# A change to a kernel

A Trainium2 kernel in raw Bass. Each change is traced through the code before it is run; then its result is given, and at the end why.

## The inputs

From the reference program:

~~~python
kernel_name = 'mk_cond_resid_d4_seqx_r4_c012d0'
~~~

The reference program's inputs, by name, type and shape:

~~~text
x: float32 [64, 64, 512]
itok_B_0_15: int32 [64]
itok_B_0_6: int32 [64]
itok_Bx257_0_4111: int32 [64, 257]
itok_B_37_3939: int32 [64]
itok_B_0_7: int32 [64]
fside_8xS_0: float32 [8, 64]
L0_cond_W: float32 [16, 512, 512]
L0_cond_b: float32 [16, 512]
L1_cond_W: float32 [512, 512]
L1_cond_A: float32 [8, 16, 512]
L1_cond_Bm: float32 [8, 512, 16]
L1_cond_scalings: float32 [8]
L2_cond_Wq: float32 [512, 512]
L2_cond_Wk: float32 [256, 512]
L2_cond_Wv: float32 [256, 512]
L2_cond_Wo: float32 [512, 512]
L2_cond_q_norm_scale: float32 [64]
L2_cond_k_norm_scale: float32 [64]
L2_cond_k_blocks: float32 [4112, 4, 16, 64]
L2_cond_v_blocks: float32 [4112, 4, 16, 64]
L3_cond_weights: float32 [8, 64, 64]
~~~

## The kernel

This version passes the check below. Parts that the changes do not touch are left out, as marked.

~~~python
import concourse.bass as bass
from concourse import mybir
from contextlib import ExitStack
F32 = mybir.dt.float32
F32R = mybir.dt.float32r
I32 = mybir.dt.int32
ALU = mybir.AluOpType
ACT = mybir.ActivationFunctionType
AX = mybir.AxisListType
NB, T, D = 64, 64, 512
P = 128
DC = D // P
NP = NB // 2
NE, NA, RANK, NS = 16, 8, 16, 8
H, G, HD = 8, 4, 64
GP = G // 2
BLK, NSLOT, NBLK = 16, 257, 4112
WIN = 256
NK = WIN + T
KVD = 2 * G * HD
WSLOT = (WIN + T) // BLK + 1
WHALF = (WSLOT + 1) // 2
NWIN = 254
RUNS = T // BLK + 1
NRUN = NB * RUNS
REAL_COLS = (0, 12, 12 + RUNS * BLK, 12 + RUNS * BLK + NRUN, 13 + RUNS * BLK + NRUN)
REALS = REAL_COLS[4] + 2 * HD
PREP_STEP = NP - 22
MERGE_PARTS = 4
ROW_STEP = NP - 5
EPS = 1e-6
NONE = 60000
BIG = float(2.0 ** 100)
NEGLEN = WIN + WSLOT * BLK
BITS = 9
PAIR = 2
ROWLEN = NK + 2 ** BITS
KV_SLOTS = 8
KV_AHEAD = 2
KV_EARLY = 4
PACE = 3
PV_INCS = 1
WARM, WARM_X, WARM_T, WARM_Q, WARM_KEYS = 9, 6, 6, 24, 26
OWN = P
BANK = 512
# ... lines 46 to 50 left out
def build(nc, a):
    ctx = ExitStack()
    with ctx:
        def sb(name, shape, dt=F32, scope=ctx):
            return scope.enter_context(nc.sbuf_tensor(name, shape, dt))
        def sem(name):
            return ctx.enter_context(nc.semaphore(name))
        old_pairs = a["kvrows"].rearrange("(q r) n -> q (r n)", r=PAIR)
        new_rows = nc.dram_tensor("new_rows", (NB * T, KVD), F32).ap()
        x2_dram = nc.dram_tensor("x2_dram", (NP, P, D), F32).ap()
        q_dram = nc.dram_tensor("q_dram", (NB, P, GP * P), F32).ap()
        writer = nc.dram_tensor("writer", (NBLK, BLK), I32).ap()
        tok_dram = nc.dram_tensor("tok_dram", (NB, RUNS * BLK), F32).ap()
        blk_dram = nc.dram_tensor("blk_dram", (NB, RUNS), F32).ap()
        ident = sb("ident", [P, P])
        iota = sb("iota", [P, WIN])
        gains = sb("gains", [P, 2, 4, 32])
        reals = sb("reals", [P, REALS])
        fcols, mrow, run_row, scaling = (reals[:, c0:c1] for c0, c1 in zip(REAL_COLS, REAL_COLS[1:]))
        gain_in = reals[:, REAL_COLS[4]:].rearrange("p (w d) -> p w d", w=2)
        numbers = sb("numbers", [P, 1 + 2 * NB], I32)
        own_len, kvl_row, ad_row = numbers[:, 0:1], numbers[:, 1:1 + NB], numbers[:, 1 + NB:]
# ... lines 73 to 97 left out
        rows = [sb(f"rows{i}", [P, ROWLEN]) for i in range(2)]
# ... lines 99 to 140 left out
        row_sum = sb("row_sum", [P, 2, G])
        recip = sb("recip", [P, 2, G])
        pt = sb("pt", [P, 2, 2, 2, P])
        pt2 = sb("pt2", [P, 2, P])
        ot_hi, ot_lo = (sb(n, [P, 2, DC, P], F32R) for n in ("ot_hi", "ot_lo"))
        x2_in, x3, x4 = x_in, bias_in, x1
        bd = sb("bd", [P, 2, P])
        sbias = sb("sbias", [P, 2, 1])
        banks = ctx.enter_context(nc.psum_tensor("banks", [P, 8 * BANK], F32))
        ps = [banks[:, BANK * i:BANK * (i + 1)] for i in range(8)]
        ps_l0, ps_t2, ps_t3, ps_t1, ps_q, ps_kv, ps_la, ps_l1 = ps
        ps_s = [banks[:, n:n + NK] for n in S0]
        ps_kt, ps_pt, ps_pt2, ps_x = ps[3], ps[4:6], ps[6][:, 0:GP * P], ps[7]
        ps_o = ps[6][:, GP * P:2 * GP * P]
        ps_last, ps_mix = ps[0:2], ps[2:4]
        ld_ids, ld_small, ld_ident, ld_la, ld_w1, ld_lb, ld_wq, ld_wkv, ld_late, ld_wo = (sem(n) for n in (
            "ld_ids", "ld_small", "ld_ident", "ld_la", "ld_w1", "ld_lb", "ld_wq", "ld_wkv", "ld_late", "ld_wo"))
        cols_i, win_idx_ready, win_loaded = sem("cols_i"), sem("win_idx_ready"), sem("win_loaded")
        dv = sem("dv")
        pool_set, gains_ready = sem("pool_set"), sem("gains_ready")
        runs_stored, runs_loaded, none_stored = sem("runs_stored"), sem("runs_loaded"), sem("none_stored")
# ... lines 162 to 167 left out
        l0_done, t1_done, la_done, h_done = sem("l0_done"), sem("t1_done"), sem("la_done"), sem("h_done")
        t2_done, qkv_done, t3_done = sem("t2_done"), sem("qkv_done"), sem("t3_done")
# ... lines 170 to 182 left out
        ld_pair = [sem(f"ld_pair{i}") for i in range(2)]
        g_old = [sem(f"g_old{i}") for i in range(KV_SLOTS)]
        g_new = [sem(f"g_new{i}") for i in range(KV_SLOTS)]
        s_shared, s_done, kt_done, pt_done, pv_done = sem("s_shared"), sem("s_done"), sem("kt_done"), sem("pt_done"), sem("pv_done")
        wo_done, l3_done = sem("wo_done"), sem("l3_done")
        ld_mask = sem("ld_mask")
        mask_ready, sm_ready, recip_ready = sem("mask_ready"), sem("sm_ready"), sem("recip_ready")
        pt0_ready, pt1_ready, pt2_ready, ot_ready = sem("pt0_ready"), sem("pt1_ready"), sem("pt2_ready"), sem("ot_ready")
        x3_ready, x4_ready = sem("x3_ready"), sem("x4_ready")
        e_ready, kt_ready, prob_ready = sem("e_ready"), sem("kt_ready"), sem("prob_ready")
        st_out = [sem(f"st_out{i}") for i in range(2)]
        SMALL_DMAS = 2
        IN_DMAS = 5
        TOK_PARTS = 4
        PAIR_DMAS = 5
        def loop(eng, step, slots, first, end, last):
            for n in range(first):
                step(n, n // slots, n % slots)
            with eng.Fori(first // slots, last // slots) as j:
                for s in range(slots):
                    step(j * slots + s, j, s)
            for n in range(last, end):
                step(n, n // slots, n % slots)
        COLUMN_PARTS, WHOLE = ((0, D // 2), (D // 2, D)), ((0, D),)
        def is_last(pair):
            return isinstance(pair, int) and pair == NP - 1
        def on(n, lag, count):
            return not isinstance(n, int) or 0 <= n - lag < count
        def wait(eng, semaphore, value):
            if not isinstance(value, int) or value > 0:
                eng.wait_ge(semaphore, value)
        waits_passed = {"pool": sem("pool_waits_passed"), "dve": sem("dve_waits_passed")}
        def wait_alone(eng, name, semaphore, value):
            wait(eng, semaphore, value)
            if not isinstance(value, int):
                eng.sem_inc(waits_passed[name], 1)
        block = ctx.enter_context(nc.Block())
        @block.sync
        def _(sp):
# ... lines 222 to 302 left out
            sp.dma_start(wo_stage, a["wo"]).then_inc(ld_wo, 16)
            for k in range(NP, NP + 4):
                phase_one(k, k // 2, k % 2)
            for s in range(2):
                sp.wait_ge(st_q[s], (NP // 2 - s) * 16)
                sp.wait_ge(st_x2[s], NP // 2 * 16)
            sp.wait_ge(pool_set, 3)
            for s in range(2):
                sp.dma_start(mask[:, s, 0:T], a["own"]).then_inc(ld_mask, 16)
                sp.dma_start(mask[:, s, NK:], a["own"]).then_inc(ld_mask, 16)
            def load_queries(b, s):
                wait(sp, s_done, b * G - 3 * G if not isinstance(b, int) or b >= 4 else 0)
                if isinstance(b, int) and b == NB - 2:
                    sp.wait_ge(st_q[1], NP // 2 * 16)
                sp.dma_start(q_in[:, s, :, :].rearrange("p g m -> p (g m)"),
                             q_dram[bass.ds(b, 1)].rearrange("o p n -> (o p) n")).then_inc(ld_q[s], 16)
            for b in range(2):
                load_queries(b, b)
            def phase_two(b, j, s):
                if on(b, -2, NB):
                    load_queries(b + 2, (s + 2) % 4)
                if s % 2 == 0 and on(b, 6, NB):
                    k, t = (b // 2 if isinstance(b, int) else j * 2 + s // 2) - 3, 1 - s // 2
                    for i, (n0, n1) in enumerate(COLUMN_PARTS if is_last(k) else WHOLE):
                        sp.wait_ge(x4_ready, k + 1 + i)
                        sp.dma_start(a["out"][bass.ds(k, 1), :, n0:n1].rearrange("o p d -> (o p) d"), x4[:, t, n0:n1]).then_inc(st_out[t], 16)
                if s % 2 == 0 and on(b, 2, NB):
                    k, t = (b // 2 if isinstance(b, int) else j * 2 + s // 2) - 1, 1 - s // 2
                    wait(sp, x4_ready, k - 1)
                    sp.dma_start(x2_in[:, t, :], x2_dram[bass.ds(k, 1)].rearrange("o p d -> (o p) d")).then_inc(ld_pair[t], 16)
                    for h in range(2):
                        u = sp.value_load(ids_sb[0:1, 1, bass.ds(k * 2 + h, 1)], min_val=0, max_val=NS - 1)
                        sp.dma_start(bd[T * h:T * h + T, t, T * h:T * h + T],
                                     a["w3"][bass.ds(u, 1)].rearrange("o c d -> (o c) d")).then_inc(ld_pair[t], 16)
                        sp.dma_start(sbias[T * h:T * h + T, t, :],
                                     a["b3"][bass.ds(u, 1)].rearrange("o d n -> (o d) n")).then_inc(ld_pair[t], 16)
            loop(sp, phase_two, 4, 8, NB + 6, NB - 4)
            for t in range(2):
                sp.wait_ge(st_out[t], (NP // 2 + (len(COLUMN_PARTS) - 1 if t == (NP - 1) % 2 else 0)) * 16)
                sp.wait_ge(st_kv[t], NP // 2 * 16)
            sp.wait_ge(writer_stored, 48)
            sp.wait_ge(none_stored, 16)
        @block.gpsimd
        def _(pool):
            nc.gpsimd.memset(none_i[:, :], NONE).then_inc(pool_set, 1)
            nc.gpsimd.memset(neg_half[:, :], -0.5).then_inc(pool_set, 1)
            pool.wait_ge(win_idx_ready, 1)
            for w in range(2):
                pool.indirect_dma_start(out=win_i[:, w, :], out_offset=None, in_=a["windows"],
                                        in_offset=bass.IndirectOffsetOnAxis(ap=icol[:, 4 + w:5 + w], axis=0)).then_inc(win_loaded, 16)
            def store_writers():
                pool.wait_ge(none_stored, 16)
                pool.wait_ge(merged_ready, 1)
                for m in range(3):
                    n = P if m < 2 else NB
                    pool.indirect_dma_start(out=writer, out_offset=bass.IndirectOffsetOnAxis(ap=wr_idx[0:n, m:m + 1], axis=0),
                                            in_=merged_i[0:n, m, :], in_offset=None,
                                            bounds_check=NBLK - 1, oob_is_err=False).then_inc(writer_stored, 16)
            def load_writers(w0, w1):
                pool.wait_ge(writer_stored, 48)
                pool.wait_ge(cols_i, 1)
                for w in range(w0, min(w1, WHALF)):
                    pool.indirect_dma_start(out=table_i[:, w, :], out_offset=None, in_=writer,
                                            in_offset=bass.IndirectOffsetOnAxis(ap=win_both[:, w:w + 1], axis=0)).then_inc(
                                                table_loaded, 16)
            def sum_x_bias(k, j, s):
                pool.wait_ge(ld_in[s], IN_DMAS * 16 * (j + 1) - (2 * 16 if isinstance(s, int) and s == 0 else 0))
                nc.gpsimd.tensor_tensor(xb[:, s, :], x_in[:, s, :], bias_in[:, s, :], ALU.add).then_inc(xb_ready, 1)
            SIDE = {PREP_STEP + 3 * MERGE_PARTS: store_writers}
# ... lines 372 to 403 left out
            def gather_old(b):
                s = b % KV_SLOTS
                if b >= KV_SLOTS:
                    pool.wait_ge(pv_done, PV_INCS * (b - KV_SLOTS + 1))
                if s == ROT0 // (3 * KVD) and b < KV_SLOTS:
                    pool.wait_ge(q_last, 1)
                n = b - KV_AHEAD - PACE + 1
                if n >= 0:
                    pool.wait_ge(s_done, G * n + 2)
                pool.indirect_dma_start(out=kv[:, s, 0:PAIR, :].rearrange("p c n -> p (c n)"), out_offset=None, in_=old_pairs,
                                        in_offset=bass.IndirectOffsetOnAxis(ap=idx[:, b, 0:1], axis=0)).then_inc(g_old[s], 16)
            def gather_first():
                pool.wait_ge(idx_ready, 1)
                pool.wait_ge(l0_done, NP)
                for b in range(KV_EARLY):
                    gather_old(b)
            SIDE[NP - 1] = gather_first
            loop(pool, phase_one, 2, 4, NP + 1, PREP_STEP)
            def last_pow(g0, g1, count):
                t = (NP - 1) % 2
                pool.wait_ge(ss_ready, count)
                nc.gpsimd.tensor_tensor(rms[:, t, g0:g1], ss[:, t, g0:g1], neg_half[:, g0:g1], ALU.pow).then_inc(rms_ready, 1)
            last_pow(8, 12, NP)
            pool.wait_ge(h_done, NP)
            pool.wait_ge(qkv_done, NP)
            nc.gpsimd.memset(bd[:, :, :], 0.0).then_inc(pool_set, 1)
            last_pow(0, 8, NP + 1)
            pool.wait_ge(rot_ready, NP - 1)
            pool.wait_ge(tab_ready, NP)
            def gather_new(b):
                s = b % KV_SLOTS
                n = b - PACE
# ... lines 436 to 439 left out
                pool.indirect_dma_start(out=kv[0:OWN, s, 2, :], out_offset=None, in_=new_rows,
                                        in_offset=bass.IndirectOffsetOnAxis(ap=idx[0:OWN, b, 3:4], axis=0)).then_inc(g_new[s], 16)
                pool.wait_ge(g_old[s], 16 * (b // KV_SLOTS + 1))
                for c in range(2):
# ... lines 444 to 460 left out
        def _(pe):
            def keep_warm(count):
                for _ in range(count):
                    nc.tensor.transpose(ps_l0[:, 0:P], ident[:, :], ident[:, :])
            def warm_up(count):
                for _ in range(count):
                    nc.tensor.matmul(ps_l1[:, 0:P], none_i[:, 0:P].bitcast(F32), none_i[:, P:2 * P].bitcast(F32), start=True, stop=True)
# ... lines 468 to 487 left out
            def transpose_x2(k, r):
                pe.wait_ge(x2_ready, k)
                wait(pe, x2lo_ready, k - 1)
                for c in range(DC):
                    last = nc.tensor.transpose(ps_t2[:, c * P:(c + 1) * P], x2[:, r, c * P:(c + 1) * P], ident[:, :])
                last.then_inc(t2_done, 1)
# ... lines 494 to 529 left out
            def transpose_queries(k, s):
                if isinstance(k, int) and k == NP + 1:
                    pe.wait_ge(q_last, 1)
                else:
                    pe.wait_ge(rot_ready, k - 1)
                wait(pe, qt_ready, k - 2)
                for c in range(DC):
                    last = nc.tensor.transpose(ps_t3[:, c * P:(c + 1) * P], q_rot[:, s, c * P:(c + 1) * P], ident[:, :])
                last.then_inc(t3_done, 1)
# ... lines 539 to 604 left out
            def transpose_keys(b, j, s, p):
                if p == 0:
                    pe.wait_ge(g_old[s], 16 * (j + 1))
                    pe.wait_ge(g_new[s], 48 * (j + 1))
                wait(pe, kt_ready, 2 * b + p)
                for c in range(2):
                    nc.tensor.transpose(ps_kt[:, T + c * P:T + (c + 1) * P], kv[:, s, c, p * P:(p + 1) * P], ident[:, :])
                last = nc.tensor.transpose(own_kt, kv[:, s, 2, p * P:(p + 1) * P], ident[:, :])
                last.then_inc(kt_done, 1)
# ... lines 614 to 616 left out
            def phase_two(b, j, s):
# ... lines 618 to 621 left out
                def scores():
                    pe.wait_ge(ld_q[s % 4], 16 * (j * 2 + s // 4 + 1))
                    wait(pe, sm_ready, G * b)
                    pe.wait_ge(kt_ready, 2 * b + 2)
                    def piece(g, n0, n1):
                        r0, k0 = HD * (g % 2), T * (1 - g % 2)
                        return nc.tensor.matmul(banks[:, S0[g] + n0:S0[g] + n1], q_in[r0:r0 + HD, s % 4, g // 2, :],
                                                kt[r0:r0 + HD, s % 2, g // 2, k0 + n0:k0 + n1], start=True, stop=True)
# ... lines 630 to 632 left out
                    piece(3, P, NK)
                    piece(2, 0, BANK - NK).then_inc(s_done, 1)
                    pe.wait_ge(s_shared, b + 1)
                    piece(3, 0, P).then_inc(s_done, 1)
                def transpose_probs():
                    pe.wait_ge(prob_ready, G * b)
                    wait(pe, pt2_ready, b - 1)
                    wait(pe, ot_ready, b - 1)
                    for p in range(GP):
                        last = nc.tensor.transpose(ps_pt2[:, p * P:(p + 1) * P], prob[:, r % 2, (5 * p + 2) * P:(5 * p + 3) * P], ident[:, :])
                    last.then_inc(pt_done, 1)
                    for p, copied in ((0, pt0_ready), (1, pt1_ready)):
                        wait(pe, copied, b - 1)
                        for q in range(2):
                            for c in range(2):
                                last = nc.tensor.transpose(ps_pt[p][:, (q * 2 + c) * P:(q * 2 + c + 1) * P],
                                                           prob[:, r % 2, (5 * p + 3 * q + c) * P:(5 * p + 3 * q + c + 1) * P], ident[:, :])
                        last.then_inc(pt_done, 1)
                def values():
                    pe.wait_ge(pt0_ready, b)
                    pe.wait_ge(pt1_ready, b)
                    pe.wait_ge(pt2_ready, b)
                    wait(pe, ot_ready, b - 1)
                    for p in range(GP):
                        for c in range(2):
                            for q in range(2):
                                v0 = G * HD + (2 * p + q) * HD
                                nc.tensor.matmul(ps_o[HD * q:HD * q + HD, p * P:(p + 1) * P], kv[:, r, c, v0:v0 + HD], pt[:, p, q, c, :],
                                                 start=(c == 0 and p == 0), stop=False, skip_group_check=True)
                    for p in range(GP):
                        for q in range(2):
                            v0 = G * HD + (2 * p + q) * HD
                            last = nc.tensor.matmul(ps_o[HD * q:HD * q + HD, p * P:(p + 1) * P], kv[T * q:T * q + T, r, 2, v0:v0 + HD],
                                                    pt2[T * q:T * q + T, p, :], start=False, stop=(p == GP - 1), skip_group_check=True)
                    last.then_inc(pv_done, 1)
                def project(chunks, out, n0=0, n1=D):
                    for c in chunks:
                        for n, (o_part, w_part) in enumerate(((ot_hi, wo_hi), (ot_hi, wo_lo), (ot_lo, wo_hi))):
                            last = nc.tensor.matmul(out[:, n0:n1], o_part[:, pair_s, c, :], w_part[:, c, n0:n1],
                                                    start=(c == 0 and n == 0), stop=(c == DC - 1 and n == 2))
                    return last
# ... lines 674 to 678 left out
                if second_half and not behind_probs and not is_last(pair):
                    project(range(DC // 2, DC), ps_x).then_inc(wo_done, 1)
                if on(b, 1, NB):
                    transpose_probs()
                if second_half and behind_probs:
                    project(range(DC // 2, DC), ps_x).then_inc(wo_done, 1)
                if on(b, -1, NB):
                    transpose_keys(b + 1, j + (s == KV_SLOTS - 1), (s + 1) % KV_SLOTS, 1)
                if first_half:
                    pe.wait_ge(ot_ready, 2 * pair + 2)
                    if isinstance(b, int) and b == 3:
                        pe.wait_ge(wo_hi_ready, 1)
                        pe.wait_ge(wo_lo_ready, DC)
                    if is_last(pair):
                        for i, (n0, n1) in enumerate(COLUMN_PARTS):
                            project(range(DC), ps_last[i], n0, n1).then_inc(wo_done, 1)
                    else:
                        wait(pe, x4_ready, pair)
                        project(range(DC // 2), ps_x)
                if behind_probs:
                    values()
                if second_half:
                    pe.wait_ge(ld_pair[pair_s], PAIR_DMAS * 16 * (j * 2 + s // 4))
                    for i, (n0, n1) in enumerate(COLUMN_PARTS if is_last(pair) else WHOLE):
                        pe.wait_ge(x3_ready, pair + 1 + i)
                        nc.tensor.matmul((ps_mix[i] if is_last(pair) else ps_x)[:, n0:n1], bd[:, pair_s, :], x3[:, pair_s, n0:n1],
                                         start=True, stop=True).then_inc(l3_done, 1)
                if on(b, 1, NB) and not behind_probs:
                    values()
            loop(pe, phase_two, KV_SLOTS, KV_SLOTS, NB + 3, NB - KV_SLOTS)
        @block.scalar
        def _(act):
            act.dma_start(numbers[:, :], a["numbers"]).then_inc(ld_small, 16)
            act.dma_start(reals[:, :], a["reals"]).then_inc(ld_small, 16)
            act.wait_ge(ld_w1, 16)
            nc.scalar.activation(w1_hi[:, :, :], w1_stage, ACT.Copy).then_inc(w_hi_ready, 1)
            def copy_queries(k, j, s):
                act.wait_ge(t3_done, k - 1)
                wait(act, st_q[s], 16 * j - 16)
                nc.scalar.activation(q_t[:, s, :, :, :], ps_t3[:, :].rearrange("p (c h t) -> p h c t", c=DC, h=2),
                                     ACT.Copy).then_inc(qt_ready, 1)
            def store_queries(k, s):
                act.wait_ge(qt_ready, k - 1)
                act.dma_start(q_dram[bass.ds(k * 2 - 4, 2)].rearrange("h p n -> p h n"),
                              q_t[:, s, :, :, :].rearrange("p h c t -> p h (c t)")).then_inc(st_q[s], 16)
            def phase_one(k, j, s):
                r = 1 - s
                if on(k, 1, NP):
                    act.wait_ge(t2_done, k)
                    wait(act, qkv_done, k - 1)
                    nc.scalar.activation(x2t_hi[:, :, :].rearrange("p c t -> p (c t)"), ps_t2[:, :], ACT.Copy).then_inc(x2hi_ready, 1)
                if on(k, 2, NP) and not (isinstance(k, int) and k == NP):
# ... lines 731 to 763 left out
            act.wait_ge(h_done, NP)
            act.wait_ge(qkv_done, NP)
            nc.scalar.activation(wo_hi[:, :, :], wo_stage, ACT.Copy).then_inc(wo_hi_ready, 1)
            phase_one(NP + 1, (NP + 1) // 2, (NP + 1) % 2)
            def copy_keys(b, s, p):
                act.wait_ge(kt_done, 2 * b + p + 1)
                wait(act, s_done, G * b - G if not isinstance(b, int) or b >= 2 else 0)
                nc.scalar.activation(kt[:, s % 2, p, :], ps_kt[:, 0:T + NK], ACT.Copy).then_inc(kt_ready, 1)
            for p in range(GP):
                copy_keys(0, 0, p)
            def phase_two(b, j, s):
                def exps(g):
                    act.wait_ge(sm_ready, G * b + g + 1)
                    wait(act, pt_done, 3 * b - 3)
                    nc.scalar.activation(prob[:, s % 2, g * NK:(g + 1) * NK], sm[:, s % 2, g, :], ACT.Exp, bias=neg_max[:, s % 2, g:g + 1],
                                         scale=-1.0, accum_out=row_sum[:, s % 2, g:g + 1]).then_inc(e_ready, 1)
                def copy_second():
                    act.wait_ge(pt_done, 3 * b)
                    wait(act, pv_done, b - 1)
                    nc.scalar.activation(pt[:, 1, :, :, :].rearrange("p q c t -> p (q c t)"), ps_pt[1][:, :], ACT.Copy).then_inc(pt1_ready, 1)
                def copy_own():
                    act.wait_ge(pt_done, 3 * b - 2)
                    nc.scalar.activation(pt2[:, :, :].rearrange("p q t -> p (q t)"), ps_pt2[:, 0:GP * P], ACT.Copy).then_inc(pt2_ready, 1)
                if on(b, -1, NB):
                    copy_keys(b + 1, s + 1, 0)
                ramp = isinstance(b, int) and b < 4
                early = 1 if s % 2 == 1 or ramp else G
                if on(b, 0, NB):
                    for g in range(early):
                        exps(g)
# ... lines 794 to 803 left out
                if on(b, 1, NB):
                    pair = (b - 1) // 2 if isinstance(b, int) else j * 2 + (s - 1) // 2
                    h = (s - 1) % 2
                    act.wait_ge(pv_done, b)
                    wait(act, wo_done, pair - 1)
                    nc.scalar.activation(ot_hi[:, ((s - 1) % 4) // 2, :, T * h:T * h + T],
                                         ps_o[:, 0:2 * P].rearrange("p (c t) -> p c t", c=2 * GP), ACT.Copy).then_inc(othi_ready, 1)
            loop(act, phase_two, 4, 4, NB + 1, NB - 4)
        @block.vector
        def _(dve):
            chain = [0]
            def link(ins):
                chain[0] += 1
                ins.then_inc(dv, 1)
                dve.wait_ge(dv, chain[0])
            V = nc.vector
# ... lines 820 to 825 left out
            link(V.tensor_tensor(icol[:, 4:5], icol[:, 3:4], fcols[:, BROW:BROW + 1], ALU.add))
            V.tensor_tensor(icol[:, 5:6], icol[:, 6:7], fcols[:, BROW:BROW + 1], ALU.add).then_inc(win_idx_ready, 1)
            link(V.tensor_scalar(scol[:, 1:2], own_len, float(WIN), None, ALU.is_ge))
            link(V.tensor_tensor(scol[:, 2:3], scol[:, 1:2], icol[:, 1:2], ALU.mult))
# ... lines 830 to 853 left out
            def take_tables():
                dve.wait_ge(win_loaded, 32)
                link(V.tensor_copy(win_f[:, :, :], win_i[:, :, :]))
                link(V.tensor_copy(win_both[NB:P, :], win_i[NB:P, 0, 0:WHALF]))
                link(V.tensor_copy(win_both[0:NB, 0:WSLOT - WHALF], win_i[0:NB, 0, WHALF:]))
                link(V.tensor_copy(win_both[0:NB, WSLOT - WHALF:], win_i[0:NB, 0, WSLOT - 1:]))
                V.tensor_copy(scol[:, 5:6], scol[:, 3:4]).then_inc(cols_i, 1)
                for m in range(3):
                    for h in range(2 if m < 2 else 1):
                        link(V.tensor_copy(run_col[T * h:T * h + T, m:m + 1], win_f[T * h:T * h + T, 1, 2 * m + h:2 * m + h + 1]))
            def merge_runs(m, part):
                n = P if m < 2 else NB
                if part == 0:
                    dve.wait_ge(runs_loaded, (1 + TOK_PARTS) * 16)
                    count_later(m, n)
                for o in range(BLK * part // MERGE_PARTS, BLK * (part + 1) // MERGE_PARTS):
                    link(V.tensor_tensor_reduce(later[0:n, :], same[0:n, m, :], tok_row[0:n, :, o], 1.0, 0.0, ALU.mult, ALU.max,
                                                accum_out=merged[0:n, m, o:o + 1]))
                if part == MERGE_PARTS - 1:
                    name_writers(m, n)
            def count_later(m, n):
                link(V.tensor_scalar(same[0:n, m, :], blk_row[0:n, :], run_col[0:n, m:m + 1], None, ALU.is_equal))
                link(V.scalar_tensor_tensor(later[0:n, :], run_row[0:n, :], fcols[0:n, R0 + m:R0 + m + 1], same[0:n, m, :],
                                            ALU.is_gt, ALU.mult, accum_out=cnt[0:n, m:m + 1]))
            def name_writers(m, n):
                link(V.scalar_tensor_tensor(wr_idx[0:n, m:m + 1], cnt[0:n, m:m + 1], 8192.0, run_col[0:n, m:m + 1], ALU.mult, ALU.add))
                link(V.tensor_scalar(merged2[0:n, m, :], merged[0:n, m, :], 0.0, NONE + 1.0, ALU.is_equal, ALU.mult))
                link(V.scalar_tensor_tensor(merged_i[0:n, m, :], merged[0:n, m, :], -1.0, merged2[0:n, m, :], ALU.add, ALU.add))
                if m == 2:
                    V.tensor_copy(scol[:, 6:7], scol[:, 3:4]).then_inc(merged_ready, 1)
            def make_rows():
                link(V.memset(rows[0][:, NEGLEN:], 0.0))
                link(V.tensor_scalar(win_f[:, 0, :], win_f[:, 0, :], float(BLK), None, ALU.mult))
                link(V.tensor_tensor(rows[0][0:NB, WIN:NEGLEN].rearrange("p (w o) -> p w o", o=BLK),
                                     win_f[0:NB, 0, :].unsqueeze(2).to_broadcast([NB, WSLOT, BLK]),
                                     mrow[0:NB, 0:BLK].unsqueeze(1).to_broadcast([NB, WSLOT, BLK]), ALU.add))
                dve.wait_ge(table_loaded, 16 * WHALF)
                link(V.tensor_copy(rows[0][NB:P, WIN:WIN + WHALF * BLK], table_i[NB:P, :, :].rearrange("p w o -> p (w o)")))
                link(V.tensor_copy(rows[0][NB:P, WIN + WHALF * BLK:NEGLEN],
                                   table_i[0:NB, 0:WSLOT - WHALF, :].rearrange("p w o -> p (w o)")))
                link(V.tensor_copy(rows[0][:, 0:WIN], rows[0][:, WIN:WIN + 1].to_broadcast([P, WIN])))
            def shift_rows(part):
                for i in range(3 * part, min(3 * part + 3, BITS - 1)):
                    n = BITS - 1 - i
                    size = NK + 2 ** n - 1
                    src, dst = rows[i % 2], rows[(i + 1) % 2]
                    link(V.tensor_tensor(shifted[:, 0:size], src[:, 2 ** n:2 ** n + size], src[:, 0:size], ALU.subtract))
                    link(V.scalar_tensor_tensor(dst[:, 0:size], shifted[:, 0:size], bits[:, n:n + 1], src[:, 0:size], ALU.mult, ALU.add))
                if part == 2:
                    link(V.tensor_tensor(shifted[:, 0:T], rows[0][:, WIN - 1:NK - 1], rows[0][:, WIN:NK], ALU.subtract))
                    link(V.scalar_tensor_tensor(rows[0][:, NK:NK + T], shifted[:, 0:T], bits[:, 0:1], rows[0][:, WIN:NK], ALU.mult, ALU.add))
                    V.tensor_copy(rows[0][:, WIN:NK], rows[0][:, NK:NK + T]).then_inc(rows_ready, 1)
            def take_indices():
                dve.wait_ge(idx_t, 1)
                tview = ps_la[:, P:].rearrange("p (c w b) -> p c w b", c=3, w=2)
                V.tensor_scalar(idx[:, :, 0], tview[:, 0, 0, :], 1.0 / PAIR, None, ALU.mult)
                for c in range(PAIR):
                    V.tensor_copy(idx[:, :, 1 + c], tview[:, c, 1, :])
                V.tensor_copy(idx[:, :, 3], tview[:, 2, 1, :]).then_inc(idx_ready, 1)
# ... lines 913 to 937 left out
            SIDE = {2: take_tables, ROW_STEP: make_rows, NP - 1: take_indices}
# ... lines 939 to 943 left out
            def add_x1(k, s):
                dve.wait_ge(l0_done, k + 1)
                dve.wait_ge(xb_ready, k + 1)
                wait(dve, t1_done, k - 1)
                wait(dve, x2_ready, k - 1)
                V.tensor_tensor(x1[:, s, :], ps_l0[:, :], xb[:, s, :], ALU.add).then_inc(x1_ready, 1)
            def split_x2(k):
                dve.wait_ge(x2hi_ready, k)
                V.tensor_tensor(x2t_lo[:, :, :].rearrange("p c t -> p (c t)"), ps_t2[:, :],
                                x2t_hi[:, :, :].rearrange("p c t -> p (c t)").bitcast(F32), ALU.subtract).then_inc(x2lo_ready, 1)
            def split_inputs(i):
                dve.wait_ge(w_hi_ready, 2 + i)
                V.tensor_tensor(wqkv_lo[:, :, D * i:D * i + D], wqkv_stage[:, :, D * i:D * i + D],
                                wqkv_hi[:, :, D * i:D * i + D].bitcast(F32), ALU.subtract).then_inc(wqkv_lo_ready, 1)
            def phase_one(k, j, s):
# ... lines 959 to 983 left out
                elif on(k, 1, NP):
# ... lines 985 to 991 left out
                    for w, src, g0, n in ((0, ps_q, 0, 8), (1, ps_kv, 8, 4)):
# ... lines 993 to 997 left out
                        last = V.tensor_tensor(rot_b[:, g0:g0 + n, 32:64], u[:, :, 0:32], t[:, 3, :].unsqueeze(1).to_broadcast([P, n, 32]),
                                               ALU.mult)
                    last.then_inc(ab_ready, 1)
                if on(k, 0, NP):
                    dve.wait_ge(h_done, k + 1)
                    wait(dve, t2_done, k - 1)
                    wait(dve, st_x2[s], 16 * j)
                    V.tensor_tensor(x2[:, s, :], ps_l1[:, :], x1[:, s, :], ALU.add).then_inc(x2_ready, 1)
            loop(dve, phase_one, 2, 4, NP + 2, PREP_STEP)
            def make_mask(b, s):
                wait(dve, sm_ready, G * b - G)
                V.tensor_copy(mask[:, s % 2, NK - 1:NK], beyond[:, bass.ds(b, 1)])
                V.tensor_scalar(mask[:, s % 2, T:NK - 1], iota[:, 0:WIN - 1], first_key[:, bass.ds(b, 1)], BIG,
                                ALU.is_lt, ALU.mult).then_inc(mask_ready, 1)
            dve.wait_ge(wo_hi_ready, 1)
            for c in range(DC):
                V.tensor_tensor(wo_lo[:, c, :], wo_stage[:, c, :], wo_hi[:, c, :].bitcast(F32), ALU.subtract).then_inc(wo_lo_ready, 1)
            dve.wait_ge(ld_late, 16)
            dve.wait_ge(ld_mask, 4 * 16)
            make_mask(0, 0)
            def phase_two(b, j, s):
                def copy_first():
                    dve.wait_ge(pt_done, 3 * b - 1)
                    wait(dve, pv_done, b - 1)
                    V.tensor_copy(pt[:, 0, :, :, :].rearrange("p q c t -> p (q c t)"), ps_pt[0][:, :]).then_inc(pt0_ready, 1)
                def split_outputs():
                    dve.wait_ge(othi_ready, b)
                    h, t = (s - 1) % 2, ((s - 1) % 4) // 2
                    V.tensor_tensor(ot_lo[:, t, :, T * h:T * h + T], ps_o[:, 0:2 * P].rearrange("p (c t) -> p c t", c=2 * GP),
                                    ot_hi[:, t, :, T * h:T * h + T].bitcast(F32), ALU.subtract).then_inc(ot_ready, 1)
                added, finished = s % 2 == 0 and on(b, 4, NB), s % 2 == 1 and on(b, 5, NB)
                pair, pair_s = (b // 2 if isinstance(b, int) else j * 2 + s // 2) - 2, s // 2
                def masked(g):
                    dve.wait_ge(s_done, G * b + G)
                    wait_alone(dve, "dve", e_ready, G * b + g - 2 * G + 1)
                    k0 = T * (1 - g % 2)
                    V.tensor_tensor_reduce(sm[:, s % 2, g, :], ps_s[g], mask[:, s % 2, k0:k0 + NK], 1.0, 3.0e38,
                                           ALU.add, ALU.min, accum_out=neg_max[:, s % 2, g:g + 1]).then_inc(sm_ready, 1)
                if on(b, 0, NB):
                    dve.wait_ge(mask_ready, b + 1)
                    masked(0)
                if finished:
                    wait(dve, st_out[pair_s], 16 * (j - 1))
                    for i, (n0, n1) in enumerate(COLUMN_PARTS if is_last(pair) else WHOLE):
                        dve.wait_ge(l3_done, pair + 1 + i)
                        dve.wait_ge(x3_ready, pair + 1 + i)
                        V.scalar_tensor_tensor(x4[:, pair_s, n0:n1], (ps_mix[i] if is_last(pair) else ps_x)[:, n0:n1], sbias[:, pair_s, 0:1],
                                               x3[:, pair_s, n0:n1], ALU.add, ALU.add).then_inc(x4_ready, 1)
                if on(b, 0, NB):
                    masked(1)
                if s % 2 == 1 and on(b, 1, NB):
                    copy_first()
                if on(b, 0, NB):
                    masked(2)
                    masked(3)
                if added:
                    dve.wait_ge(ld_pair[pair_s], PAIR_DMAS * 16 * j)
                    for i, (n0, n1) in enumerate(COLUMN_PARTS if is_last(pair) else WHOLE):
                        dve.wait_ge(wo_done, pair + 1 + i)
                        V.tensor_tensor(x3[:, pair_s, n0:n1], (ps_last[i] if is_last(pair) else ps_x)[:, n0:n1], x2_in[:, pair_s, n0:n1],
                                        ALU.add).then_inc(x3_ready, 1)
                if s % 2 == 0 and on(b, 1, NB):
                    copy_first()
                if on(b, 0, NB):
                    dve.wait_ge(e_ready, G * b + G)
                    wait(dve, prob_ready, G * b - G)
                    V.reciprocal(recip[:, s % 2, :], row_sum[:, s % 2, :]).then_inc(recip_ready, 1)
                    dve.wait_ge(recip_ready, b + 1)
                    for g in range(G):
                        V.tensor_scalar(prob[:, s % 2, g * NK:(g + 1) * NK], prob[:, s % 2, g * NK:(g + 1) * NK], recip[:, s % 2, g:g + 1], None,
                                        ALU.mult).then_inc(prob_ready, 1)
                if on(b, -1, NB):
                    make_mask(b + 1, s + 1)
                if on(b, 1, NB):
                    split_outputs()
            loop(dve, phase_two, 4, 8, NB + 4, NB - 4)
def kernel(x, itok_B_0_15, itok_B_0_6, itok_Bx257_0_4111, itok_B_37_3939, itok_B_0_7, fside_8xS_0, L0_cond_W, L0_cond_b,
           L1_cond_W, L1_cond_A, L1_cond_Bm, L1_cond_scalings, L2_cond_Wq, L2_cond_Wk, L2_cond_Wv, L2_cond_Wo,
           L2_cond_q_norm_scale, L2_cond_k_norm_scale, L2_cond_k_blocks, L2_cond_v_blocks, L3_cond_weights):
    import numpy as np
    import concourse.bacc as bacc
    from concourse.bass_utils import run_bass_kernel_spmd
    A = np.ascontiguousarray
# ... lines 1081 to 1121 left out
    arrays.update({
# ... lines 1123 to 1129 left out
        "numbers": A(np.concatenate([np.tile(kvl, 2)[:, None], np.broadcast_to(kvl, (P, NB)),
# ... lines 1131 to 1137 left out
    aps = {n: nc.dram_tensor("in_" + n, v.shape, mybir.dt.from_np(v.dtype), kind="ExternalInput").ap() for n, v in arrays.items()}
    aps["out"] = nc.dram_tensor("out", (NP, P, D), F32, kind="ExternalOutput").ap()
# ... lines 1140 to 1143 left out
~~~

## The check

Each version is built for the chip and then run in the instruction-level simulator with its race detector on. The run must end, and the outputs must be finite and agree with the reference within bounds. A version can fail by a data race, a semaphore race, a deadlock, NaN or inf, wrong values, a read of memory that it has not written, or a refusal by the build. The simulator fills memory that was never written with NaN and refuses most reads of bytes that still belong to an earlier tile.

## Change 1, to the kernel above

~~~diff
--- before.py
+++ after.py
@@ -63,6 +63,7 @@
         tok_dram = nc.dram_tensor("tok_dram", (NB, RUNS * BLK), F32).ap()
         blk_dram = nc.dram_tensor("blk_dram", (NB, RUNS), F32).ap()
         ident = sb("ident", [P, P])
+        eyes = sb("eyes", [P, T])
         iota = sb("iota", [P, WIN])
         gains = sb("gains", [P, 2, 4, 32])
         reals = sb("reals", [P, REALS])
@@ -144,15 +145,16 @@
         pt2 = sb("pt2", [P, 2, P])
         ot_hi, ot_lo = (sb(n, [P, 2, DC, P], F32R) for n in ("ot_hi", "ot_lo"))
         x2_in, x3, x4 = x_in, bias_in, x1
-        bd = sb("bd", [P, 2, P])
-        sbias = sb("sbias", [P, 2, 1])
+        w3 = sb("w3", [P, 2, T])
+        sbias = sb("sbias", [P, 2, 2])
+        w3_in = sb("w3_in", [P, 2, T])
         banks = ctx.enter_context(nc.psum_tensor("banks", [P, 8 * BANK], F32))
         ps = [banks[:, BANK * i:BANK * (i + 1)] for i in range(8)]
         ps_l0, ps_t2, ps_t3, ps_t1, ps_q, ps_kv, ps_la, ps_l1 = ps
         ps_s = [banks[:, n:n + NK] for n in S0]
         ps_kt, ps_pt, ps_pt2, ps_x = ps[3], ps[4:6], ps[6][:, 0:GP * P], ps[7]
         ps_o = ps[6][:, GP * P:2 * GP * P]
-        ps_last, ps_mix = ps[0:2], ps[2:4]
+        ps_last, ps_mix = ps[0:2], (ps[7][:, 0:D // 2], ps[5][:, 0:D // 2])
         ld_ids, ld_small, ld_ident, ld_la, ld_w1, ld_lb, ld_wq, ld_wkv, ld_late, ld_wo = (sem(n) for n in (
             "ld_ids", "ld_small", "ld_ident", "ld_la", "ld_w1", "ld_lb", "ld_wq", "ld_wkv", "ld_late", "ld_wo"))
         cols_i, win_idx_ready, win_loaded = sem("cols_i"), sem("win_idx_ready"), sem("win_loaded")
@@ -188,13 +190,13 @@
         ld_mask = sem("ld_mask")
         mask_ready, sm_ready, recip_ready = sem("mask_ready"), sem("sm_ready"), sem("recip_ready")
         pt0_ready, pt1_ready, pt2_ready, ot_ready = sem("pt0_ready"), sem("pt1_ready"), sem("pt2_ready"), sem("ot_ready")
-        x3_ready, x4_ready = sem("x3_ready"), sem("x4_ready")
+        x3_ready, x4_ready, w3_ready = sem("x3_ready"), sem("x4_ready"), sem("w3_ready")
         e_ready, kt_ready, prob_ready = sem("e_ready"), sem("kt_ready"), sem("prob_ready")
         st_out = [sem(f"st_out{i}") for i in range(2)]
         SMALL_DMAS = 2
         IN_DMAS = 5
         TOK_PARTS = 4
-        PAIR_DMAS = 5
+        PAIR_DMAS = 7
         def loop(eng, step, slots, first, end, last):
             for n in range(first):
                 step(n, n // slots, n % slots)
@@ -306,7 +308,8 @@
             for s in range(2):
                 sp.wait_ge(st_q[s], (NP // 2 - s) * 16)
                 sp.wait_ge(st_x2[s], NP // 2 * 16)
-            sp.wait_ge(pool_set, 3)
+            sp.wait_ge(h_done, NP)
+            sp.wait_ge(qkv_done, NP)
             for s in range(2):
                 sp.dma_start(mask[:, s, 0:T], a["own"]).then_inc(ld_mask, 16)
                 sp.dma_start(mask[:, s, NK:], a["own"]).then_inc(ld_mask, 16)
@@ -323,22 +326,25 @@
                     load_queries(b + 2, (s + 2) % 4)
                 if s % 2 == 0 and on(b, 6, NB):
                     k, t = (b // 2 if isinstance(b, int) else j * 2 + s // 2) - 3, 1 - s // 2
-                    for i, (n0, n1) in enumerate(COLUMN_PARTS if is_last(k) else WHOLE):
-                        sp.wait_ge(x4_ready, k + 1 + i)
-                        sp.dma_start(a["out"][bass.ds(k, 1), :, n0:n1].rearrange("o p d -> (o p) d"), x4[:, t, n0:n1]).then_inc(st_out[t], 16)
+                    for i, (n0, n1) in enumerate(COLUMN_PARTS):
+                        if i == 0 or is_last(k):
+                            sp.wait_ge(x4_ready, k + 1 + i)
+                        sp.dma_start(a["out"][bass.ds(k, 1), :, n0:n1].rearrange("o (h c) n -> c (o h) n", h=2),
+                                     x4[T * i:T * i + T, t, :].rearrange("c (h n) -> c h n", h=2)).then_inc(st_out[t], 16)
                 if s % 2 == 0 and on(b, 2, NB):
                     k, t = (b // 2 if isinstance(b, int) else j * 2 + s // 2) - 1, 1 - s // 2
                     wait(sp, x4_ready, k - 1)
                     sp.dma_start(x2_in[:, t, :], x2_dram[bass.ds(k, 1)].rearrange("o p d -> (o p) d")).then_inc(ld_pair[t], 16)
                     for h in range(2):
                         u = sp.value_load(ids_sb[0:1, 1, bass.ds(k * 2 + h, 1)], min_val=0, max_val=NS - 1)
-                        sp.dma_start(bd[T * h:T * h + T, t, T * h:T * h + T],
+                        sp.dma_start(w3_in[T * h:T * h + T, t, :],
                                      a["w3"][bass.ds(u, 1)].rearrange("o c d -> (o c) d")).then_inc(ld_pair[t], 16)
-                        sp.dma_start(sbias[T * h:T * h + T, t, :],
-                                     a["b3"][bass.ds(u, 1)].rearrange("o d n -> (o d) n")).then_inc(ld_pair[t], 16)
+                        for i in range(2):
+                            sp.dma_start(sbias[T * i:T * i + T, t, h:h + 1],
+                                         a["b3"][bass.ds(u, 1)].rearrange("o d n -> (o d) n")).then_inc(ld_pair[t], 16)
             loop(sp, phase_two, 4, 8, NB + 6, NB - 4)
             for t in range(2):
-                sp.wait_ge(st_out[t], (NP // 2 + (len(COLUMN_PARTS) - 1 if t == (NP - 1) % 2 else 0)) * 16)
+                sp.wait_ge(st_out[t], NP // 2 * len(COLUMN_PARTS) * 16)
                 sp.wait_ge(st_kv[t], NP // 2 * 16)
             sp.wait_ge(writer_stored, 48)
             sp.wait_ge(none_stored, 16)
@@ -424,9 +430,6 @@
                 pool.wait_ge(ss_ready, count)
                 nc.gpsimd.tensor_tensor(rms[:, t, g0:g1], ss[:, t, g0:g1], neg_half[:, g0:g1], ALU.pow).then_inc(rms_ready, 1)
             last_pow(8, 12, NP)
-            pool.wait_ge(h_done, NP)
-            pool.wait_ge(qkv_done, NP)
-            nc.gpsimd.memset(bd[:, :, :], 0.0).then_inc(pool_set, 1)
             last_pow(0, 8, NP + 1)
             pool.wait_ge(rot_ready, NP - 1)
             pool.wait_ge(tab_ready, NP)
@@ -698,12 +701,18 @@
                 if behind_probs:
                     values()
                 if second_half:
-                    pe.wait_ge(ld_pair[pair_s], PAIR_DMAS * 16 * (j * 2 + s // 4))
-                    for i, (n0, n1) in enumerate(COLUMN_PARTS if is_last(pair) else WHOLE):
-                        pe.wait_ge(x3_ready, pair + 1 + i)
-                        nc.tensor.matmul((ps_mix[i] if is_last(pair) else ps_x)[:, n0:n1], bd[:, pair_s, :], x3[:, pair_s, n0:n1],
-                                         start=True, stop=True).then_inc(l3_done, 1)
-                if on(b, 1, NB) and not behind_probs:
+                    if not behind_probs and on(b, 1, NB):
+                        values()
+                    pe.wait_ge(w3_ready, pair + 1)
+                    for i, (n0, n1) in enumerate(COLUMN_PARTS):
+                        if i == 0 or is_last(pair):
+                            pe.wait_ge(x3_ready, pair + 1 + i)
+                        for h in range(2):
+                            last = nc.tensor.matmul(ps_mix[h][T * i:T * i + T, :], w3[T * h:T * h + T, pair_s, :],
+                                                    x3[T * h:T * h + T, pair_s, n0:n1], start=True, stop=True, skip_group_check=True)
+                        if i == 1 or is_last(pair):
+                            last.then_inc(l3_done, 1)
+                elif on(b, 1, NB):
                     values()
             loop(pe, phase_two, KV_SLOTS, KV_SLOTS, NB + 3, NB - KV_SLOTS)
         @block.scalar
@@ -784,6 +793,17 @@
                 def copy_own():
                     act.wait_ge(pt_done, 3 * b - 2)
                     nc.scalar.activation(pt2[:, :, :].rearrange("p q t -> p (q t)"), ps_pt2[:, 0:GP * P], ACT.Copy).then_inc(pt2_ready, 1)
+                if s % 2 == 1 and on(b, 5, NB):
+                    pair, pair_s = (b // 2 if isinstance(b, int) else j * 2 + s // 2) - 2, s // 2
+                    wait(act, st_out[pair_s], 2 * 16 * (j - 1))
+                    act.wait_ge(ld_pair[pair_s], PAIR_DMAS * 16 * j)
+                    for i in range(2 if is_last(pair) else 1):
+                        rows = slice(T * i, T * i + T) if is_last(pair) else slice(0, P)
+                        act.wait_ge(l3_done, pair + 1 + i)
+                        for h in range(2):
+                            last = nc.scalar.activation(x4[rows, pair_s, D // 2 * h:D // 2 * (h + 1)], ps_mix[h][rows, :], ACT.Identity,
+                                                        bias=sbias[rows, pair_s, h:h + 1])
+                        last.then_inc(x4_ready, 1)
                 if on(b, -1, NB):
                     copy_keys(b + 1, s + 1, 0)
                 ramp = isinstance(b, int) and b < 4
@@ -808,7 +828,7 @@
                     wait(act, wo_done, pair - 1)
                     nc.scalar.activation(ot_hi[:, ((s - 1) % 4) // 2, :, T * h:T * h + T],
                                          ps_o[:, 0:2 * P].rearrange("p (c t) -> p c t", c=2 * GP), ACT.Copy).then_inc(othi_ready, 1)
-            loop(act, phase_two, 4, 4, NB + 1, NB - 4)
+            loop(act, phase_two, 4, 8, NB + 4, NB - 4)
         @block.vector
         def _(dve):
             chain = [0]
@@ -1009,6 +1029,8 @@
                 V.tensor_copy(mask[:, s % 2, NK - 1:NK], beyond[:, bass.ds(b, 1)])
                 V.tensor_scalar(mask[:, s % 2, T:NK - 1], iota[:, 0:WIN - 1], first_key[:, bass.ds(b, 1)], BIG,
                                 ALU.is_lt, ALU.mult).then_inc(mask_ready, 1)
+            for h in range(2):
+                link(V.tensor_copy(eyes[T * h:T * h + T, :], ident[T * h:T * h + T, T * h:T * h + T]))
             dve.wait_ge(wo_hi_ready, 1)
             for c in range(DC):
                 V.tensor_tensor(wo_lo[:, c, :], wo_stage[:, c, :], wo_hi[:, c, :].bitcast(F32), ALU.subtract).then_inc(wo_lo_ready, 1)
@@ -1025,7 +1047,7 @@
                     h, t = (s - 1) % 2, ((s - 1) % 4) // 2
                     V.tensor_tensor(ot_lo[:, t, :, T * h:T * h + T], ps_o[:, 0:2 * P].rearrange("p (c t) -> p c t", c=2 * GP),
                                     ot_hi[:, t, :, T * h:T * h + T].bitcast(F32), ALU.subtract).then_inc(ot_ready, 1)
-                added, finished = s % 2 == 0 and on(b, 4, NB), s % 2 == 1 and on(b, 5, NB)
+                added = s % 2 == 0 and on(b, 4, NB)
                 pair, pair_s = (b // 2 if isinstance(b, int) else j * 2 + s // 2) - 2, s // 2
                 def masked(g):
                     dve.wait_ge(s_done, G * b + G)
@@ -1036,13 +1058,6 @@
                 if on(b, 0, NB):
                     dve.wait_ge(mask_ready, b + 1)
                     masked(0)
-                if finished:
-                    wait(dve, st_out[pair_s], 16 * (j - 1))
-                    for i, (n0, n1) in enumerate(COLUMN_PARTS if is_last(pair) else WHOLE):
-                        dve.wait_ge(l3_done, pair + 1 + i)
-                        dve.wait_ge(x3_ready, pair + 1 + i)
-                        V.scalar_tensor_tensor(x4[:, pair_s, n0:n1], (ps_mix[i] if is_last(pair) else ps_x)[:, n0:n1], sbias[:, pair_s, 0:1],
-                                               x3[:, pair_s, n0:n1], ALU.add, ALU.add).then_inc(x4_ready, 1)
                 if on(b, 0, NB):
                     masked(1)
                 if s % 2 == 1 and on(b, 1, NB):
@@ -1056,6 +1071,8 @@
                         dve.wait_ge(wo_done, pair + 1 + i)
                         V.tensor_tensor(x3[:, pair_s, n0:n1], (ps_last[i] if is_last(pair) else ps_x)[:, n0:n1], x2_in[:, pair_s, n0:n1],
                                         ALU.add).then_inc(x3_ready, 1)
+                    wait(dve, l3_done, pair - 1)
+                    V.tensor_tensor(w3[:, pair_s, :], w3_in[:, pair_s, :], eyes[:, :], ALU.add).then_inc(w3_ready, 1)
                 if s % 2 == 0 and on(b, 1, NB):
                     copy_first()
                 if on(b, 0, NB):
@@ -1070,7 +1087,7 @@
                     make_mask(b + 1, s + 1)
                 if on(b, 1, NB):
                     split_outputs()
-            loop(dve, phase_two, 4, 8, NB + 4, NB - 4)
+            loop(dve, phase_two, 4, 8, NB + 3, NB - 4)
 def kernel(x, itok_B_0_15, itok_B_0_6, itok_Bx257_0_4111, itok_B_37_3939, itok_B_0_7, fside_8xS_0, L0_cond_W, L0_cond_b,
            L1_cond_W, L1_cond_A, L1_cond_Bm, L1_cond_scalings, L2_cond_Wq, L2_cond_Wk, L2_cond_Wv, L2_cond_Wo,
            L2_cond_q_norm_scale, L2_cond_k_norm_scale, L2_cond_k_blocks, L2_cond_v_blocks, L3_cond_weights):
~~~

### Trace

1. Hunks in order.
 - `eyes` [P,T] is added. `bd` gives way to `w3` and `w3_in` [P,2,T], and `sbias` grows to [P,2,2].
 - `ps_mix` moves from banks 2 and 3 to columns 0:256 of banks 7 and 5.
 - `w3_ready` is added, and `PAIR_DMAS` goes from 5 to 7.
 - SP: `pool_set` 3 becomes `h_done`/`qkv_done` NP. There are two output stores per pair, `w3_in` loads, four `sbias` loads, and a new final `st_out` count.
 - Pool: the `bd` memset and its two waits go.
 - PE: `values()` moves before the third-layer matmuls, which become 64x64 tiles.
 - ACT: it takes over writing `x4`, and its loop runs to NB + 4.
 - DVE: it builds `eyes` and `w3`, drops `finished`, and its loop runs to NB + 3.

2. Arithmetic and layout. `w3 = w3_in + eyes` adds the identity, so the product contains the residual x3. For batch h and column half i, the matmul writes `ps_mix[h][T*i:T*i+T, :]`. ACT puts that in `x4[T*i+c, 256*h+n]`, and the store maps it to out row 64h+c, column 256i+n. `sbias[T*i+c, t, h]` is b3 of batch h at c. These agree. `"(o h)"` merges legally: the stride of o, P*D, is twice that of h, 64*D.

3. DMA counts. Per pair there are x2 (1), `w3_in` (2) and `sbias` (4), which is 7. DVE at b=4 has j=1 and waits for 112; at b=8, 224. ACT at b=5 has j=1 and waits for 112. `st_out` gains 32 per pair, and ACT at b=9 (j=2, slot 0) waits for 32, pair 0's stores. The final 16*2*16 = 512 matches 16 pairs per slot.

4. Loop ends. PE does pair 0 at b=4 and pair 31 at b=66. DVE's `added` last runs at 66, and NB + 3 includes it. ACT's x4 runs at odd b from 5 to 67, and NB + 4 includes 67. `l3_done` rises once per pair and twice for pair 31, and `x4_ready` likewise; `l3_done, pair + 1 + i` fits. Lines 794 to 803 of ACT are left out, so their guards at b = 65 to 67 cannot be read.

5. New buffers. `eyes` is linked after `ident`, which PE has long been using by then. `w3_in` is read after the `ld_pair` wait. SP's overwrite waits for `x4_ready >= k-1`, which means pair k-2 has finished. All 64 rows of each half of `w3_in` are loaded, so the zeros from the removed memset are not needed. The printed waiter on `pool_set` 3 goes with it, and SP takes over the memset's two waits.

6. Is x3 rewritten while an old matmul still reads it? `l3_done, pair - 1` stands after the x3 write. The x3 write waits for `wo_done`, whose increment sits on a PE matmul issued after pair-2's third-layer matmuls. The Trainium skill's TensorE page says matmuls start and complete in program order. Closed. The write of `w3` has its own explicit wait.

7. Row tiles and operands. h=0 uses rows 0-63 and bank 7; h=1 uses rows 64-127 and bank 5. Different row tiles therefore never share a bank within this group. The column tiles are partitions 0 and 64, legal starts. ACT reads fp32 PSUM and takes a [P,1] bias, as its page allows. In the last pair ACT reads partitions 0-63 while i=1 writes 64-127, which are different quadrants.

8. Is bank 5 free when the third-layer matmuls write it? Bank 5 is `ps_pt[1]`. At b=4 transposes for block 3 fill it, and `values()` waits for `pt1_ready >= 4`, after ACT's copy. `values()` now precedes the matmuls in either `behind_probs` case. This side is guarded.

9. Is bank 5 still intact when ACT reads it? Pair 0:
 - PE at b=4 writes `ps_mix[1]`, and `l3_done` becomes 1.
 - ACT reads it at the head of its step 5 and raises `x4_ready` to 1.
 - PE at b=5 runs `transpose_probs()`, which writes all of `ps_pt[1]`, the same bytes.

 The transposes wait for `prob_ready, G * b` = 20, `pt2_ready` 4, `ot_ready` 4, `pt0_ready` 4 and `pt1_ready` 4. `prob_ready` 20 comes from DVE's step 4, which needs `e_ready` 20, from ACT's step 4. `ot_ready` 4 comes from DVE's step 4 after `othi_ready` 4, the last printed work of ACT's step 4. `pt1_ready` 4 belongs to block 3, copied before `values()` in PE's step 4. Every one of these can be reached before ACT's step 5 read.

10. Does any other PE wait in step 5 cover that read? `wait(pe, x4_ready, pair)` stands in `first_half`, after `transpose_probs()` in program order. `transpose_keys(6, ..., 1)` waits for `kt_ready` 13, which follows the x4 read on ACT, but it too stands after the transposes. `scores()` needs `sm_ready` 20 and `kt_ready` 12, and `transpose_keys` with p=0 needs `kt_ready` 12, all from step 4. The incrementer of `s_shared` and lines 674 to 678 are left out; no printed wait orders the read. With bank 7 alone the `first_half` wait was enough, because transposes never touch bank 7. Moving half the result to bank 5 puts an earlier writer in its path.

11. A middle trip, b=9 with pair 2: the transposes need `prob_ready` 36 and `pt1_ready` 8, while ACT's read of pair 2 raises `x4_ready` to 3. The same gap appears at each odd b up to 63.

12. The last trip. At b=65 ACT reads pair 30 from banks 7 and 5. PE's `is_last` branch skips `wait(pe, x4_ready, pair)`, formerly harmless because the last result went to banks 2 and 3. At b=66 PE writes banks 7 and 5 after `w3_ready` 32 and `x3_ready` 32. DVE reaches those through `wo_done`, `l3_done` 31 and `ld_pair`, whose load waited only for `x4_ready` 30. Nothing printed on PE or DVE waits for 31, so pair 30's read is unordered here as well.

13. Deadlock check: ACT's step 5 head waits for PE's step 4, whose `values()` precedes `l3_done`; of DVE and ACT that needs only step 4. No cycle appears.

14. Weighing. Layout, counts and new buffers hold. Two PSUM overwrites lack ordering: bank 5 at odd steps from b=5, and banks 7 and 5 at b=66. In either, timing may let the read finish first, but the detector looks for ordering, and the Trainium skill's PSUM page says a TensorE write against a ScalarE access on one bank and quadrant is a collision. The forecast is a data race, first on bank 5 between ACT's x4 read and PE's probability transposes.

Verdict before the run: it fails with a data race (chance of passing: 12 in 100).

### Result

The version failed with a data race.

~~~text
PsumBankConflict: PSUM bank conflict (core 0): PE WRITE(banks) and the earlier Activation READ(banks) both use PSUM bank 5, partitions 0-31, and nothing orders them: the earlier instruction is Activation instruction #308 and engine PE is only synchronized with Activation instructions through #306.
Prior Instruction I-5874 : ACT Activation out=[dt.float32@x1_set+256:[[1024, 128], [1, 256]]] in=[dt.float32@banks_set+2560:[[4096, 128], [1, 256]], dt.float32@sbias_set+1:[[4, 128], [1, 1]], 1, 0] func=ActivationFunctionType.Identity  update:S[x4_ready]++1
Current Instruction I-4271 :  PE Matmult wait:S[pt1_ready]>=4 out=[dt.float32@banks_set+2560:[[4096, 128], [1, 128]]] in=[dt.float32@ident_set:[[128, 128], [1, 128]], dt.float32@big_set+3200:[[5120, 128], [1, 128]]] start_tensor_calc=True stop_tensor_calc=True is_transpose=True tile_size=(128, 128) tile_position=(0, 0) 
~~~

## Trying a fix

Step 9 found this: instruction #308 is ACT's `x4` read of `ps_mix[1]`, and the transpose waiting for `pt1_ready` 4 overwrites bank 5. Step 12 names the same gap at b=66. One `x4_ready` wait before `transpose_probs()`, for every `first_half`, supplies both orderings.

~~~diff
--- before.py
+++ after.py
@@ -682,4 +682,6 @@
                 if second_half and not behind_probs and not is_last(pair):
                     project(range(DC // 2, DC), ps_x).then_inc(wo_done, 1)
+                if first_half:
+                    wait(pe, x4_ready, pair)
                 if on(b, 1, NB):
                     transpose_probs()
@@ -697,5 +699,4 @@
                             project(range(DC), ps_last[i], n0, n1).then_inc(wo_done, 1)
                     else:
-                        wait(pe, x4_ready, pair)
                         project(range(DC // 2), ps_x)
                 if behind_probs:
~~~

At b=5 PE waits for `x4_ready` 1 before bank 5 is rewritten; at b=65 it waits for 31, before b=66 writes banks 7 and 5. ACT's read needs PE only through its preceding step, so no cycle appears. The wait is moved and no count changes. The remaining risk lies in ACT's left-out lines, in left-out flag definitions and in a second fault later in the run, which the early stop may have hidden. Chance of passing: 80 in 100.

The patched version passed the check.

The pass confirms that the moved wait orders ACT's reads before the rewrites of bank 5 and before b=66; the b=66 gap was not tested alone, and the patched version was not run on a chip. It cures the fault. The wait also holds back the transposes into `ps_pt2` and `ps_pt[0]` and, at b=65, the projections into `ps_last`. Narrower places are before the `ps_pt[1]` transposes and before the last pair's `ps_mix` matmuls.

## Why change 1 failed

The rule is in the message and on the Trainium skill's PSUM page: a TensorE write and a ScalarE read of one bank and quadrant must be ordered. Overlapping on a chip, they raise `PSUM_COLLISION` and corrupt reads; a late read takes probabilities as output. A chip is exposed too (not run). Before the change, ordinary pairs used only bank 7, and the last pair's result had banks 2 and 3.

The trace in hindsight. The forecast was right, by the reported cause. Steps 9 and 10 decided it.

Step 12 has a false number: "`wo_done`, `l3_done` 31". The line is `wait(dve, l3_done, pair - 1)`, so for pair 31 DVE waits for 30. The conclusion stands, since `l3_done` counts PE matmuls and not ACT's read. That second gap, at b=66, was never reported, since the failing run stopped earlier. The patched version closes it with the same moved wait.

Step 10 left `s_shared` and lines 674 to 678 open; the message settles that they give no order for the b=5 pair. Step 4's doubt about ACT lines 794 to 803 is settled only by the pass of the patched version.

To carry over. When a change moves a matmul result into a PSUM bank that another PE step also writes, find the first later PE write to that bank in a quadrant that the reader reads, and check that it is ordered after the read, by a wait on the reader's increment or by a chain of waits through other engines. A wait that guarded the old bank may come too late in program order, or be skipped on the last trip.
